# A change to a kernel

A Trainium2 kernel in raw Bass. Each change is traced through the code before it is run; then its result is given, and at the end why.

## The inputs

From the reference program:

~~~python
kernel_name = 'mk_gnn_preln_d1_gnn_r32_c66ab1'
~~~

The reference program's inputs, by name, type and shape:

~~~text
x: float32 [3125, 128]
src: int32 [53125]
dst: int32 [53125]
edge_attr_10: float32 [53125, 10]
edge_attr_4: float32 [53125, 4]
node_vec1: float32 [3125, 1]
L0_gnn_W_sc0: float32 [32, 32]
L0_gnn_W_sc1: float32 [32, 32]
L0_gnn_W_l10: float32 [32, 32]
L0_gnn_W_l11: float32 [32, 32]
L0_gnn_W_l20: float32 [64, 32]
L0_gnn_W_l21: float32 [64, 32]
L0_gnn_W_fc1: float32 [10, 100]
L0_gnn_W_fc2: float32 [100, 128]
~~~

## The kernel

This version passes the check below.

~~~python
import math
from contextlib import ExitStack
import concourse.bass as bass
from concourse import mybir
P = 128
NODES, FEAT, MUL = 3125, 128, 32
EDGES, BASIS, HID = 53125, 10, 100
CHUNKS = -(-NODES // P)
NP = CHUNKS * P
TQ = 4
QE = TQ * P
QUADS = -(-EDGES // QE)
BODY = 8
SLOTS = 8
EARLY = 4
TURNS = QUADS // BODY
TILES = QUADS * TQ
LEAD = 3
SLOTS_C = CHUNKS + LEAD
FLUSH_AT = (1, 4)
LAST_FLUSHED = 2 * TURNS - LEAD
WIN = 42
NK = 4
AHEAD = 7
AGG_CUTS = (0, 24, 50, 76)
LN_EPS = 1e-5
STD_AT = 3
WARM = 12
ROUND_UP = 0.51
assert QUADS % BODY == 0 and SLOTS == BODY and EARLY < AHEAD < SLOTS
C_SELF = math.sin(math.pi / 8) / math.sqrt(MUL)
C_AGG = (math.cos(math.pi / 8) / math.sqrt(2 * MUL) / math.sqrt(16.0)
         / math.sqrt(HID) / math.sqrt(MUL))
C_DOT = C_AGG / math.sqrt(3.0)
C_FC1 = 1.0 / math.sqrt(BASIS)
BATCHES = [(0, 4), (4, 8), (12, 13)]
GROUPS = [(c, min(4, CHUNKS - c)) for c in range(0, CHUNKS, 4)]
COLS = CHUNKS + EARLY * TQ
COL_BATCHES = BATCHES + [(CHUNKS + q * TQ, TQ) for q in range(EARLY)]
COL_GROUPS = GROUPS + [(CHUNKS + q * TQ, TQ) for q in range(EARLY)]
BATCH_OF = [next(i for i, (b, m) in enumerate(COL_BATCHES) if b <= c < b + m) for c, _ in COL_GROUPS]
W_IN, W_SELF, W_AGG, W_DOT = 0, 128, 256, 384
W_COLS = W_DOT + 3 * 64
C_IDENT, C_IOTA = 0, 128
C_DUE = C_IOTA + WIN
C_NODE_W = C_DUE + QUADS
C_ATTR = C_NODE_W + W_COLS
C_FC2 = C_ATTR + SLOTS_C
C_COLS = C_FC2 + P
def edge_conv_program(nc, x, consts, fc1_w, src_idx, dst_tiles, dst_quads,
                      edge_at, lengths, y_table, out):
    f32, i32 = mybir.dt.float32, mybir.dt.int32
    ALU = mybir.AluOpType
    ACT = mybir.ActivationFunctionType
    AX = mybir.AxisListType
    ctx = ExitStack()
    with ctx:
        def sb(name, shape, dt=f32):
            return ctx.enter_context(nc.sbuf_tensor(name, shape, dt))
        def pb(name):
            return ctx.enter_context(nc.psum_tensor(name, [P, 512], f32))
        def sem(name):
            return ctx.enter_context(nc.semaphore(name))
        out_sb = sb("out_sb", [P, SLOTS_C, FEAT])
        x_sb = out_sb[:, LEAD:, :]
        c_sb = sb("c_sb", [P, C_COLS])
        w_sb = c_sb[:, C_NODE_W:C_NODE_W + W_COLS]
        attr_all = c_sb[:, C_ATTR:C_ATTR + SLOTS_C]
        attr_sb = attr_all[:, LEAD:]
        fc2_sb = c_sb[0:HID, C_FC2:C_FC2 + P]
        stats = sb("stats", [P, COLS, 6])
        m_neg = sb("m_neg", [P, COLS])
        m_diff = sb("m_diff", [P, COLS])
        v_sum = sb("v_sum", [P, COLS])
        m_sq = sb("m_sq", [P, COLS])
        var = sb("var", [P, COLS])
        std = sb("std", [P, COLS])
        rstd = sb("rstd", [P, COLS])
        y_scale = sb("y_scale", [P, COLS])
        xn = sb("xn", [P, CHUNKS, FEAT])
        h_t = sb("h_t", [P, CHUNKS, P])
        y_sb = xn
        ones = sb("ones", [P, P])
        fc1_sb = sb("fc1_sb", [BODY * BASIS, BODY, HID])
        len_sb = sb("len_sb", [BODY * BASIS, (TURNS + 1) * QE])
        idx_sb = sb("idx_sb", [P, TILES + AHEAD * TQ], i32)
        idx_now = sb("idx_now", [P, SLOTS, TQ], i32)
        dst_sb = sb("dst_sb", [P, TILES + TQ], i32)
        dst_rel = sb("dst_rel", [P, TILES + TQ])
        ea_sb = sb("ea_sb", [P, TILES + TQ, NK])
        dq_sb = sb("dq_sb", [QUADS, QE], i32)
        q_min = sb("q_min", [QUADS, 1])
        q_max = sb("q_max", [QUADS, 1])
        q_span = sb("q_span", [QUADS, 1])
        diag = sb("diag", [QUADS, 2, QUADS])
        base_row = sb("base_row", [1, 1 + QUADS], i32)
        span_top = sb("span_top", [P, 1])
        rounds_sb = sb("rounds_sb", [P, 1], i32)
        slack = sb("slack", [P, QUADS])
        slack_min = sb("slack_min", [P, 1])
        one_round = sb("one_round", [P, 1])
        complete = sb("complete", [P, 1])
        again = sb("again", [P, 2], i32)
        h_sb = sb("h_sb", [HID, 2, QE])
        y_src = sb("y_src", [P, SLOTS, TQ, FEAT + 1])
        prod = sb("prod", [P, 2, TQ, 2, FEAT])
        sel = sb("sel", [P, 2, TQ, NK, WIN])
        agg = sb("agg", [P, NK, SLOTS_C * P])
        blank = sb("blank", [P, 1, 1])
        stage_sb = sb("stage_sb", [P, NK, P])
        fc1_ps = [pb(f"fc1_ps{i}") for i in range(2)]
        w_ps = [pb(f"w_ps{i}") for i in range(2)]
        agg_ps = [pb(f"agg_ps{i}") for i in range(2)]
        win_ps = pb("win_ps")
        flush_ps = pb("flush_ps")
        y_ps = w_ps + agg_ps
        self_ps = [flush_ps, agg_ps[1]]
        s_x = [sem(f"s_x{i}") for i in range(len(BATCHES))]
        s_const = sem("s_const")
        s_fc = sem("s_fc")
        s_idx = sem("s_idx")
        s_dst = sem("s_dst")
        s_dq = sem("s_dq")
        s_ea = sem("s_ea")
        s_len = sem("s_len")
        s_ones = sem("s_ones")
        s_zero = sem("s_zero")
        s_chain = sem("s_chain")
        s_diag = sem("s_diag")
        s_win = sem("s_win")
        s_rounds = sem("s_rounds")
        s_mean = sem("s_mean")
        s_var = sem("s_var")
        s_std = sem("s_std")
        s_warm = sem("s_warm")
        s_xn = sem("s_xn")
        s_xt = sem("s_xt")
        s_ht = sem("s_ht")
        s_y = sem("s_y")
        s_ysb = sem("s_ysb")
        s_table = sem("s_table")
        s_self = sem("s_self")
        s_skip = sem("s_skip")
        s_wscaled = sem("s_wscaled")
        idx_staged = sem("idx_staged")
        y_free = sem("y_free")
        quads_begun = sem("quads_begun")
        gathered = [sem(f"gathered{j}") for j in range(SLOTS)]
        fc1_done = sem("fc1_done")
        silu_done = sem("silu_done")
        fc2_done = sem("fc2_done")
        sel_done = sem("sel_done")
        prod_a_done = sem("prod_a_done")
        prod_b_done = sem("prod_b_done")
        agg_done = sem("agg_done")
        summed = sem("summed")
        moved = sem("moved")
        s_blank = sem("s_blank")
        s_again = sem("s_again")
        staged = sem("staged")
        stages = sem("stages")
        cleared = sem("cleared")
        mapped = sem("mapped")
        flushed = sem("flushed")
        s_out = sem("s_out")
        all_stored = sem("all_stored")
        ident = c_sb[:, C_IDENT:C_IDENT + P]
        iota = c_sb[:, C_IOTA:C_IOTA + WIN]
        x_rows = x[:, 0:FEAT].rearrange("(c p) f -> p c f", p=P)
        y_early = y_src[:, 0:EARLY, :, :].rearrange("p q t f -> p (q t) f")
        def columns(chunks, c, n):
            if c < CHUNKS:
                return chunks[:, c:c + n, :]
            return y_early[:, c - CHUNKS:c - CHUNKS + n, 0:FEAT]
        y_rows = y_table.rearrange("(c p) f -> p c f", p=P)
        out_rows = out.rearrange("(c p) f -> p c f", p=P)
        def last_chunks(c):
            return nc.s_assert_within(
                c, LEAD, SLOTS_C - 1,
                skip_runtime_bounds_check_because="first + count is SLOTS_C, as both come from one flag")
        def clear_agg(engine, part):
            cuts = [c * P // 4 for c in AGG_CUTS] + [SLOTS_C * P]
            where = agg[:, :, cuts[part]:cuts[part + 1]]
            if part < 2:
                engine.memset(where, 0.0).then_inc(s_zero, 1)
            else:
                engine.memzero(where).then_inc(s_zero, 1)
        block = ctx.enter_context(nc.Block())
        @block.sync
        def _(sp):
            def load_x(i):
                c, n = BATCHES[i]
                sp.dma_start(x_sb[:, c:c + n, :], x_rows[:, c:c + n, :]).then_inc(s_x[i], 16)
            sp.sem_inc(s_out, 16)
            sp.dma_start(idx_sb[:, :], src_idx).then_inc(s_idx, 16)
            load_x(0)
            sp.dma_start(c_sb[:, :], consts).then_inc(s_const, 16)
            load_x(1)
            load_x(2)
            sp.dma_start(dq_sb[:, :], dst_quads).then_inc(s_dq, 16)
            sp.dma_start(dst_sb[:, :], dst_tiles).then_inc(s_dst, 16)
            sp.dma_start(fc1_sb[:, :, :], fc1_w).then_inc(s_fc, 16)
            sp.dma_start(ea_sb[:, :, :], edge_at).then_inc(s_ea, 16)
            sp.dma_start(len_sb[:, :], lengths).then_inc(s_len, 16)
            for g, (c, n) in enumerate(GROUPS):
                sp.wait_ge(s_ysb, g + 1)
                sp.dma_start(y_rows[:, c:c + n, :], y_sb[:, c:c + n, :]).then_inc(s_table, 16)
            sp.wait_ge(s_again, 2)
            rounds = nc.sync.value_load(rounds_sb[0:1, 0:1], min_val=1, max_val=NP)
            first = nc.sync.value_load(again[0:1, 0:1], min_val=LEAD, max_val=LEAD + LAST_FLUSHED)
            count = nc.sync.value_load(again[0:1, 1:2], min_val=CHUNKS - LAST_FLUSHED, max_val=CHUNKS)
            with nc.sync.Fori(0, rounds) as r:
                with nc.sync.Fori(0, TURNS) as b:
                    turn = r * TURNS + b
                    sp.wait_ge(flushed, turn * 2 + 3)
                    sp.wait_ge(s_out, turn * 16 + 16)
                    sp.dma_start(out_rows[:, bass.ds(b * 2, 2), :],
                                 out_sb[:, bass.ds(b * 2, 2), :]).then_inc(s_out, 16)
            stores = rounds * TURNS + 1
            with nc.sync.Fori(0, count) as k:
                sp.wait_ge(flushed, rounds * (TURNS * 2) + k + 2)
                sp.wait_ge(s_out, stores * 16 + k * 16)
                c = last_chunks(first + k)
                sp.dma_start(out_rows[:, bass.ds(c, 1), :],
                             out_sb[:, bass.ds(c, 1), :]).then_inc(s_out, 16)
            sp.wait_ge(s_out, stores * 16 + count * 16)
            sp.sem_inc(all_stored, 1)
        @block.gpsimd
        def _(pool):
            nc.gpsimd.memset(blank[:, :, :], 0.0).then_inc(s_blank, 1)
            clear_agg(nc.gpsimd, 0)
            pool.wait_ge(s_idx, 16)
            for q in range(EARLY):
                for t in range(TQ):
                    pool.indirect_dma_start(
                        y_src[:, q, t, :], None, x[:, :],
                        bass.IndirectOffsetOnAxis(idx_sb[:, q * TQ + t:q * TQ + t + 1], 0),
                    ).then_inc(gathered[q], 16)
            nc.gpsimd.memset(out_sb[:, 0:LEAD, :], 0.0).then_inc(s_blank, 1)
            def gather(j, step):
                pool.wait_ge(idx_staged, step + 1)
                pool.wait_ge(y_free, step + 1)
                pool.sem_inc(quads_begun, 1)
                slot = (j + EARLY) % SLOTS
                for t in range(TQ):
                    pool.indirect_dma_start(
                        y_src[:, slot, t, 0:FEAT], None, y_table[:, :],
                        bass.IndirectOffsetOnAxis(idx_now[:, slot, t:t + 1], 0),
                    ).then_inc(gathered[slot], 16)
            pool.wait_ge(s_rounds, 1)
            rounds = nc.gpsimd.value_load(rounds_sb[0:1, 0:1], min_val=1, max_val=NP)
            pool.wait_ge(s_table, 16 * len(GROUPS))
            with nc.gpsimd.Fori(1, rounds * TURNS) as b:
                for j in range(BODY):
                    gather(j, b * BODY + j)
            for j in range(BODY - EARLY):
                gather(j, rounds * QUADS + j)
        @block.scalar
        def _(act):
            nc.scalar.preload_act_table(ACT.Sqrt)
            clear_agg(nc.scalar, 2)
            def stage(q_col, slot):
                nc.scalar.copy(idx_now[:, slot, :], idx_sb[:, q_col]).then_inc(idx_staged, 1)
            act.wait_ge(s_idx, 16)
            act.sem_inc(idx_staged, BODY)
            for q in range(EARLY, AHEAD):
                stage(slice(q * TQ, (q + 1) * TQ), q)
            def centre(g):
                c, n = COL_GROUPS[g]
                act.wait_ge(s_mean, BATCH_OF[g] + 1)
                for k in range(c, c + n):
                    nc.scalar.activation(columns(xn, k, 1), columns(x_sb, k, 1), ACT.Identity,
                                         bias=m_neg[:, k:k + 1], scale=2.0).then_inc(s_xn, 1)
            def relu(g):
                c, n = COL_GROUPS[g]
                act.wait_ge(s_xt, g + 1)
                nc.scalar.activation(columns(h_t, c, n),
                                     fc1_ps[g % 2][:, 0:n * P].rearrange("p (n f) -> p n f", f=P),
                                     ACT.Relu).then_inc(s_ht, 1)
            def deviations(c, n, count):
                act.wait_ge(s_var, count)
                nc.scalar.activation(std[:, c:c + n], var[:, c:c + n], ACT.Sqrt).then_inc(s_std, 1)
            for g in range(len(COL_GROUPS) + 1):
                if g < len(COL_GROUPS):
                    centre(g)
                if g == STD_AT:
                    deviations(0, CHUNKS, 1)
                if g >= 1:
                    relu(g - 1)
            deviations(CHUNKS, EARLY * TQ, 2)
            def silu(i):
                nc.scalar.activation(h_sb[:, i, :], fc1_ps[i][0:HID, :], ACT.Silu,
                                     scale=C_FC1).then_inc(silu_done, 1)
            act.wait_ge(fc1_done, 1)
            silu(0)
            clear_agg(nc.scalar, 3)
            act.wait_ge(s_rounds, 1)
            rounds = nc.scalar.value_load(rounds_sb[0:1, 0:1], min_val=1, max_val=NP)
            with nc.scalar.Fori(0, rounds) as r:
                with nc.scalar.Fori(0, TURNS) as b:
                    for j in range(BODY):
                        step = r * QUADS + b * BODY + j
                        act.wait_ge(fc1_done, step + 2)
                        silu((j + 1) % 2)
                        act.wait_ge(y_free, step + BODY + AHEAD + 1 - EARLY)
                        stage(bass.ds((b * BODY + j + AHEAD) * TQ, TQ), (j + AHEAD) % SLOTS)
        @block.vector
        def _(dve):
            links = [0]
            def link(ins):
                links[0] += 1
                ins.then_inc(s_chain, 1)
                dve.wait_ge(s_chain, links[0])
            def statistics(i):
                c, n = COL_BATCHES[i]
                if c < CHUNKS:
                    dve.wait_ge(s_x[i], 16)
                else:
                    dve.wait_ge(gathered[(c - CHUNKS) // TQ], 16 * TQ)
                for k in range(c, c + n):
                    last = nc.vector.bn_stats(stats[:, k, :], columns(x_sb, k, 1).rearrange("p o f -> p (o f)"))
                link(last)
                nc.vector.scalar_tensor_tensor(m_neg[:, c:c + n], stats[:, c:c + n, 1], -1.0,
                                               stats[:, c:c + n, 4], ALU.mult,
                                               ALU.subtract).then_inc(s_mean, 1)
            def variances(c, n):
                cs = slice(c, c + n)
                m0, v0, m1, v1 = (stats[:, cs, k] for k in (1, 2, 4, 5))
                nc.vector.tensor_tensor(v_sum[:, cs], v0, v1, ALU.add)
                link(nc.vector.tensor_tensor(m_diff[:, cs], m0, m1, ALU.subtract))
                nc.vector.tensor_scalar(v_sum[:, cs], v_sum[:, cs], 1.0 / FEAT, LN_EPS, ALU.mult, ALU.add)
                link(nc.vector.scalar_tensor_tensor(m_sq[:, cs], m_diff[:, cs], 0.25, m_diff[:, cs],
                                                    ALU.mult, ALU.mult))
                nc.vector.tensor_tensor(var[:, cs], m_sq[:, cs], v_sum[:, cs], ALU.add).then_inc(s_var, 1)
            def scales(c, n, attr_of, count):
                cs = slice(c, c + n)
                dve.wait_ge(s_std, count)
                link(nc.vector.reciprocal(rstd[:, cs], std[:, cs]))
                link(nc.vector.scalar_tensor_tensor(y_scale[:, cs], rstd[:, cs], 0.5, attr_of,
                                                    ALU.mult, ALU.mult))
            def table(g):
                c, n = COL_GROUPS[g]
                dve.wait_ge(s_y, g + 1)
                nc.vector.tensor_tensor(
                    columns(y_sb, c, n), y_ps[g % 4][:, 0:n * P].rearrange("p (c f) -> p c f", f=FEAT),
                    y_scale[:, c:c + n].unsqueeze(2).to_broadcast([P, n, FEAT]), ALU.mult).then_inc(s_ysb, 1)
            nc.vector.memset(ones[:, :], 1.0).then_inc(s_ones, 1)
            clear_agg(nc.vector, 1)
            dve.sem_inc(y_free, BODY + SLOTS - EARLY)
            dve.sem_inc(summed, 1)
            nb, ng = len(BATCHES), len(GROUPS)
            for i in range(nb):
                statistics(i)
            variances(0, CHUNKS)
            dve.wait_ge(s_const, 16)
            nc.vector.tensor_scalar(w_sb[:, W_SELF:W_AGG], w_sb[:, W_SELF:W_AGG], C_SELF, None,
                                    ALU.mult).then_inc(s_wscaled, 1)
            dve.wait_ge(s_dq, 16)
            nc.vector.tensor_reduce(q_min[:, :], dq_sb[:, :], AX.X, ALU.min)
            link(nc.vector.tensor_reduce(q_max[:, :], dq_sb[:, :], AX.X, ALU.max))
            link(nc.vector.tensor_tensor(q_span[:, :], q_max[:, :], q_min[:, :], ALU.subtract))
            for a, ends in enumerate((q_min, q_span)):
                last = nc.vector.tensor_scalar(diag[:, a, :], ident[0:QUADS, 0:QUADS], ends[:, 0:1], None,
                                               ALU.mult)
            last.then_inc(s_diag, 1)
            scales(0, CHUNKS, attr_sb, 1)
            statistics(nb)
            table(0)
            table(1)
            table(2)
            statistics(nb + 1)
            for g in range(3, ng):
                table(g)
            dve.wait_ge(s_win, 1)
            nc.vector.memset(base_row[:, 0:1], 0)
            nc.vector.tensor_scalar(base_row[:, 1:], win_ps[0:1, 0:QUADS], float(LEAD * P), None, ALU.add)
            nc.vector.tensor_tensor(slack[:, :], win_ps[:, 0:QUADS], c_sb[:, C_DUE:C_DUE + QUADS],
                                    ALU.subtract)
            link(nc.vector.tensor_reduce(span_top[:, :], win_ps[:, QUADS:2 * QUADS], AX.X, ALU.max))
            nc.vector.tensor_scalar(rounds_sb[:, :], span_top[:, :], 1.0 / WIN, ROUND_UP,
                                    ALU.mult, ALU.add).then_inc(s_rounds, 1)
            nc.vector.tensor_scalar(one_round[:, :], span_top[:, :], float(WIN), float(LAST_FLUSHED),
                                    ALU.is_lt, ALU.mult)
            link(nc.vector.tensor_reduce(slack_min[:, :], slack[:, :], AX.X, ALU.min))
            link(nc.vector.scalar_tensor_tensor(complete[:, :], slack_min[:, :], 0.0, one_round[:, :],
                                                ALU.is_ge, ALU.mult))
            nc.vector.tensor_scalar(again[:, 0:1], complete[:, :], float(LEAD), None,
                                    ALU.add).then_inc(s_again, 1)
            nc.vector.tensor_scalar(again[:, 1:2], complete[:, :], -1.0, float(CHUNKS), ALU.mult,
                                    ALU.add).then_inc(s_again, 1)
            dve.wait_ge(s_rounds, 1)
            dve.wait_ge(s_again, 2)
            rounds = nc.vector.value_load(rounds_sb[0:1, 0:1], min_val=1, max_val=NP)
            first = nc.vector.value_load(again[0:1, 0:1], min_val=LEAD, max_val=LEAD + LAST_FLUSHED)
            count = nc.vector.value_load(again[0:1, 1:2], min_val=CHUNKS - LAST_FLUSHED, max_val=CHUNKS)
            for q in range(2, EARLY):
                statistics(nb + q)
            variances(CHUNKS, EARLY * TQ)
            dve.wait_ge(s_dst, 16)
            nc.vector.tensor_tensor(
                dst_rel[:, 0:TILES].rearrange("p (q t) -> p q t", t=TQ),
                dst_sb[:, 0:TILES].rearrange("p (q t) -> p q t", t=TQ),
                win_ps[:, 0:QUADS].unsqueeze(2).to_broadcast([P, QUADS, TQ]), ALU.subtract)
            link(nc.vector.tensor_tensor(dst_rel[:, TILES:], dst_sb[:, TILES:],
                                         win_ps[:, 0:1].to_broadcast([P, TQ]), ALU.subtract))
            link(nc.vector.tensor_scalar(dst_rel[:, TILES:], dst_rel[:, TILES:], float(WIN), None,
                                         ALU.subtract))
            nc.vector.tensor_scalar(w_sb[:, W_AGG:W_DOT], w_sb[:, W_AGG:W_DOT], C_AGG, None, ALU.mult)
            for lo, hi, scale in ((0, 32, C_AGG), (32, 64, C_DOT), (64, 128, C_DOT)):
                last = nc.vector.tensor_scalar(w_sb[lo:hi, W_DOT:], w_sb[lo:hi, W_DOT:], scale, None,
                                               ALU.mult)
            last.then_inc(s_wscaled, 1)
            def build_sel(col, i):
                for t in range(TQ):
                    last = nc.vector.scalar_tensor_tensor(
                        sel[:, i, t, :, :],
                        iota.unsqueeze(1).to_broadcast([P, NK, WIN]),
                        dst_rel[:, bass.ds(col + t, 1)],
                        ea_sb[:, bass.ds(col + t, 1), :].rearrange("p o k -> p (o k)").unsqueeze(2)
                        .to_broadcast([P, NK, WIN]),
                        ALU.is_equal, ALU.mult)
                last.then_inc(sel_done, 1)
            dve.wait_ge(s_ea, 16)
            build_sel(0, 0)
            scales(CHUNKS, EARLY * TQ, y_early[:, :, FEAT], 2)
            for q in range(EARLY):
                table(ng + q)
            for g, (c, n) in enumerate(GROUPS):
                dve.wait_ge(s_self, g + 1)
                ps = self_ps[g % 2]
                for k in range(n):
                    last = nc.vector.scalar_tensor_tensor(
                        x_sb[:, c + k, :], ps[:, k * P:(k + 1) * P], y_scale[:, c + k:c + k + 1],
                        x_sb[:, c + k, :], ALU.mult, ALU.add)
                last.then_inc(s_skip, 1)
            dve.wait_ge(s_skip, len(GROUPS))
            nc.vector.memset(agg_ps[1][:, 0:NK * WIN], 0.0).then_inc(agg_done, 1)
            dve.wait_ge(s_zero, 4)
            dve.wait_ge(s_ysb, ng + EARLY)
            def add_sums(base, i, step):
                dve.wait_ge(agg_done, step + 1)
                dve.wait_ge(summed, step + 1)
                here = agg[:, :, bass.ds(base, WIN)]
                nc.vector.tensor_tensor(
                    here, here, agg_ps[i][:, 0:NK * WIN].rearrange("p (k n) -> p k n", k=NK),
                    ALU.add).then_inc(summed, 1)
            def stage(c, n, adds):
                dve.wait_ge(mapped, n)
                dve.wait_ge(summed, adds)
                dve.sem_inc(stages, 1)
                nc.vector.tensor_copy(stage_sb[:, :, :], agg[:, :, bass.ds(c * P, P)]).then_inc(staged, 1)
                dve.wait_ge(staged, n)
                dve.sem_inc(stages, 1)
                nc.vector.tensor_copy(agg[:, :, bass.ds(c * P, P)],
                                      blank[:, :, :].to_broadcast([P, NK, P])).then_inc(cleared, 1)
                dve.wait_ge(cleared, n)
            def to_output(c, n, turn):
                dve.wait_ge(mapped, n + 1)
                dve.wait_ge(flushed, n)
                dve.wait_ge(s_out, turn * 16 + 16)
                nc.vector.scalar_tensor_tensor(
                    out_sb[:, bass.ds(c, 1), :].rearrange("p o f -> p (o f)"), flush_ps[:, 0:P],
                    attr_all[:, bass.ds(c, 1)], out_sb[:, bass.ds(c, 1), :].rearrange("p o f -> p (o f)"),
                    ALU.mult, ALU.add).then_inc(flushed, 1)
            dve.sem_inc(mapped, 1)
            dve.sem_inc(flushed, 1)
            dve.wait_ge(s_blank, 2)
            with nc.vector.Fori(0, rounds) as r:
                with nc.vector.Fori(0, TURNS) as b:
                    turn = r * TURNS + b
                    for j in range(BODY):
                        i = j % 2
                        quad = b * BODY + j
                        step = r * QUADS + quad
                        base = nc.vector.value_load(base_row[0:1, bass.ds(quad, 1)],
                                                    min_val=0, max_val=SLOTS_C * P - WIN)
                        dve.wait_ge(fc2_done, step + 1)
                        dve.wait_ge(gathered[j], turn * (16 * TQ) + 16 * TQ)
                        w = w_ps[i][:, :].rearrange("p (t k u) -> p t k u", t=TQ, k=4)
                        y = y_src[:, j, :, 0:FEAT].rearrange("p t (k u) -> p t k u", k=4)
                        pr = prod[:, i, :, :, :].rearrange("p t a (k u) -> p t a k u", k=4)
                        nc.vector.tensor_tensor(
                            pr[:, :, :, 0, :], w[:, :, 0:2, :],
                            y[:, :, 0:1, :].to_broadcast([P, TQ, 2, MUL]), ALU.mult)
                        nc.vector.tensor_tensor(
                            pr[:, :, 0, 1:4, :], w[:, :, 2:3, :].to_broadcast([P, TQ, 3, MUL]),
                            y[:, :, 1:4, :], ALU.mult).then_inc(prod_a_done, 1)
                        nc.vector.tensor_tensor(
                            pr[:, :, 1, 1:4, :], w[:, :, 3:4, :].to_broadcast([P, TQ, 3, MUL]),
                            y[:, :, 1:4, :], ALU.mult).then_inc(prod_b_done, 1)
                        add_sums(base, 1 - i, step)
                        build_sel((quad + 1) * TQ, (j + 1) % 2)
                        dve.wait_ge(prod_b_done, step + 1)
                        dve.sem_inc(y_free, 1)
                        for k, at in enumerate(FLUSH_AT):
                            n = turn * 2 + k + 1
                            if j == at:
                                stage(b * 2 + k, n, step + 2)
                            if j == at + 2:
                                to_output(b * 2 + k, n, turn)
                dve.wait_ge(sel_done, (r + 1) * QUADS + 1)
                nc.vector.tensor_scalar(dst_rel[:, :], dst_rel[:, :], float(WIN), None,
                                        ALU.subtract).then_inc(moved, 1)
                nc.vector.tensor_copy(base_row[:, 0:1], base_row[:, QUADS:]).then_inc(moved, 1)
                dve.wait_ge(moved, r * 3 + 2)
                nc.vector.tensor_scalar(base_row[:, 1:], base_row[:, 1:], float(WIN), float(SLOTS_C * P - WIN),
                                        ALU.add, ALU.min).then_inc(moved, 1)
                dve.wait_ge(moved, r * 3 + 3)
            base = nc.vector.value_load(base_row[0:1, 0:1], min_val=0, max_val=SLOTS_C * P - WIN)
            add_sums(base, (QUADS - 1) % 2, rounds * QUADS)
            with nc.vector.Fori(0, count) as k:
                n = rounds * (TURNS * 2) + k + 1
                c = last_chunks(first + k)
                stage(c, n, rounds * QUADS + 2)
                to_output(c, n, rounds * TURNS)
        @block.tensor
        def _(pe):
            pe.wait_ge(s_ones, 1)
            for _ in range(WARM):
                last = nc.tensor.matmul(win_ps[:, 0:P], ones[:, :], ones[:, :], start=True, stop=True)
            last.then_inc(s_warm, 1)
            pe.wait_ge(s_const, 16)
            ng = len(COL_GROUPS)
            for g in range(ng + 1):
                if g < ng:
                    c, n = COL_GROUPS[g]
                    if g >= 2:
                        pe.wait_ge(s_ht, g - 1)
                    for k in range(n):
                        pe.wait_ge(s_xn, c + k + 1)
                        last = nc.tensor.transpose(fc1_ps[g % 2][:, k * P:(k + 1) * P],
                                                   columns(xn, c + k, 1).rearrange("p o f -> p (o f)"),
                                                   ident)
                    last.then_inc(s_xt, 1)
                if g:
                    c, n = COL_GROUPS[g - 1]
                    pe.wait_ge(s_ht, g)
                    if g >= 5:
                        pe.wait_ge(s_ysb, g - 4)
                    for k in range(n):
                        last = nc.tensor.matmul(y_ps[(g - 1) % 4][:, k * P:(k + 1) * P],
                                                columns(h_t, c + k, 1).rearrange("p o f -> p (o f)"),
                                                w_sb[:, W_IN:W_IN + P], start=True, stop=True)
                    last.then_inc(s_y, 1)
                if g == len(GROUPS):
                    pe.wait_ge(s_diag, 1)
                    pe.wait_ge(s_warm, 1)
                    nc.tensor.matmul(win_ps[:, 0:2 * QUADS], ones[0:QUADS, :],
                                     diag[:, :, :].rearrange("q a n -> q (a n)"),
                                     start=True, stop=True).then_inc(s_win, 1)
            def fc1(col, group, i):
                nc.tensor.matmul(fc1_ps[i][0:HID, :], fc1_sb[:, group, :], len_sb[:, col],
                                 start=True, stop=True).then_inc(fc1_done, 1)
            def fc2(i):
                for t in range(TQ):
                    last = nc.tensor.matmul(w_ps[i][:, t * P:(t + 1) * P], h_sb[:, i, t * P:(t + 1) * P],
                                            fc2_sb[:, :], start=True, stop=True)
                last.then_inc(fc2_done, 1)
            pe.wait_ge(s_wscaled, 2)
            pe.wait_ge(s_again, 2)
            rounds = nc.tensor.value_load(rounds_sb[0:1, 0:1], min_val=1, max_val=NP)
            count = nc.tensor.value_load(again[0:1, 1:2], min_val=CHUNKS - LAST_FLUSHED, max_val=CHUNKS)
            pe.wait_ge(s_wscaled, 1)
            ng = len(GROUPS)
            for g, (c, n) in enumerate(GROUPS):
                if g == 1:
                    pe.wait_ge(s_ysb, ng + 1)
                if g >= 2:
                    pe.wait_ge(s_skip, g - 1)
                ps = self_ps[g % 2]
                for k in range(n):
                    last = nc.tensor.matmul(ps[:, k * P:(k + 1) * P], h_t[:, c + k, :],
                                            w_sb[:, W_SELF:W_SELF + P], start=True, stop=True)
                last.then_inc(s_self, 1)
                if g == 0:
                    pe.wait_ge(s_fc, 16)
                    pe.wait_ge(s_len, 16)
                    pe.wait_ge(s_ht, ng + EARLY)
                    fc1(slice(0, QE), 0, 0)
                    fc1(slice(0, QE), 1, 1)
                if g == 1:
                    pe.wait_ge(s_ysb, ng + EARLY)
                    pe.wait_ge(silu_done, 1)
                    fc2(0)
            pe.wait_ge(s_skip, ng)
            def linear(n):
                pe.wait_ge(staged, n)
                pe.wait_ge(flushed, n)
                o = flush_ps[:, 0:P]
                nc.tensor.matmul(o, stage_sb[:, 0, :], w_sb[:, W_AGG:W_AGG + P], start=True, stop=False)
                for d in range(3):
                    cols = o.rearrange("p (k u) -> p k u", k=4)[:, 0:d + 2:d + 1, :]
                    wd = w_sb[:, W_DOT + 64 * d:W_DOT + 64 * (d + 1)].rearrange("p (k u) -> p k u", k=2)
                    last = nc.tensor.matmul(cols, stage_sb[:, 1 + d, :], wd, start=False, stop=(d == 2))
                last.then_inc(mapped, 1)
            with nc.tensor.Fori(0, rounds) as r:
                with nc.tensor.Fori(0, TURNS) as b:
                    for j in range(BODY):
                        i = j % 2
                        step = r * QUADS + b * BODY + j
                        pe.wait_ge(silu_done, step + 2)
                        fc2((j + 1) % 2)
                        fc1(bass.ds((b + (j + 2) // BODY) * QE, QE), (j + 2) % BODY, i)
                        pe.wait_ge(sel_done, step + 1)
                        pe.wait_ge(prod_a_done, step + 1)
                        for t in range(TQ):
                            nc.tensor.matmul(agg_ps[i][:, 0:WIN], prod[:, i, t, 0, :], sel[:, i, t, 0, :],
                                             start=(t == 0), stop=(t == TQ - 1))
                        pe.wait_ge(prod_b_done, step + 1)
                        for t in range(TQ):
                            last = nc.tensor.matmul(agg_ps[i][:, WIN:NK * WIN], prod[:, i, t, 1, :],
                                                    sel[:, i, t, 1:NK, :].rearrange("p k n -> p (k n)"),
                                                    start=(t == 0), stop=(t == TQ - 1))
                        last.then_inc(agg_done, 1)
                        for k, at in enumerate(FLUSH_AT):
                            if j == at + 1:
                                linear((r * TURNS + b) * 2 + k + 1)
            with nc.tensor.Fori(0, count) as k:
                linear(rounds * (TURNS * 2) + k + 1)
def kernel(x, src, dst, edge_attr_10, edge_attr_4, node_vec1, L0_gnn_W_sc0, L0_gnn_W_sc1,
           L0_gnn_W_l10, L0_gnn_W_l11, L0_gnn_W_l20, L0_gnn_W_l21, L0_gnn_W_fc1, L0_gnn_W_fc2):
    import numpy as np
    import concourse.bacc as bacc
    from concourse.bass_utils import run_bass_kernel_spmd
    f = np.float32
    def by_direction(a):
        v = a[:, MUL:].reshape(-1, MUL, 3).transpose(0, 2, 1).reshape(-1, 3 * MUL)
        return np.concatenate([a[:, :MUL], v], axis=1)
    def padded(a, rows):
        o = np.zeros((rows,) + a.shape[1:], a.dtype)
        o[:a.shape[0]] = a
        return o
    def blocks(w0, w1):
        o = np.zeros((FEAT, FEAT), f)
        for k, w in enumerate((w0, w1, w1, w1)):
            o[k * MUL:(k + 1) * MUL, k * MUL:(k + 1) * MUL] = w
        return o
    x, src, dst = np.asarray(x), np.asarray(src), np.asarray(dst)
    ea, lens = np.asarray(edge_attr_4), np.asarray(edge_attr_10)
    w20, w21 = np.asarray(L0_gnn_W_l20), np.asarray(L0_gnn_W_l21)
    E = QUADS * QE
    consts = np.zeros((P, C_COLS), f)
    node_w = consts[:, C_NODE_W:C_NODE_W + W_COLS]
    node_w[:, W_IN:W_IN + P] = blocks(L0_gnn_W_l10, L0_gnn_W_l11)
    node_w[:, W_SELF:W_SELF + P] = blocks(L0_gnn_W_sc0, L0_gnn_W_sc1)
    node_w[:, W_AGG:W_AGG + P] = blocks(w20[:MUL], w21[MUL:])
    for d in range(3):
        c = W_DOT + 64 * d
        node_w[MUL * (d + 1):MUL * (d + 2), c:c + MUL] = w20[MUL:]
        node_w[:MUL, c + MUL:c + 2 * MUL] = w21[:MUL]
    consts[:, C_ATTR + LEAD:C_ATTR + SLOTS_C] = padded(np.asarray(node_vec1), NP).reshape(CHUNKS, P).T
    consts[:HID, C_FC2:C_FC2 + P] = L0_gnn_W_fc2
    consts[:, C_IDENT:C_IDENT + P] = np.eye(P, dtype=f)
    consts[:, C_IOTA:C_IOTA + WIN] = np.arange(WIN, dtype=f)
    for turn in range(TURNS):
        for k, at in enumerate(FLUSH_AT):
            consts[:, C_DUE + turn * BODY + at:C_DUE + QUADS] = max(0, (turn * 2 + k + 1 - LEAD) * P)
    fc1_w = np.zeros((BODY, BASIS, BODY, HID), f)
    for j in range(BODY):
        fc1_w[j, :, j] = L0_gnn_W_fc1
    def tiles(a, extra):
        t = a.reshape((TILES, P) + a.shape[1:])
        t = t.transpose((1, 0) + tuple(range(2, t.ndim)))
        return np.concatenate([t, t[:, :extra]], axis=1)
    src_p = padded(src, E)
    dst_p = np.concatenate([dst, np.repeat(dst[-1:], E - EDGES)])
    len_p = padded(lens, E).reshape(TURNS, BODY, QE, BASIS).transpose(1, 3, 0, 2).reshape(
        BODY * BASIS, TURNS * QE)
    arrays = {
        "x": np.concatenate([by_direction(padded(x, NP)), padded(np.asarray(node_vec1), NP)], axis=1),
        "consts": consts,
        "fc1_w": fc1_w.reshape(BODY * BASIS, BODY, HID),
        "src_idx": tiles(src_p, AHEAD * TQ),
        "dst_tiles": tiles(dst_p, TQ),
        "dst_quads": dst_p.reshape(QUADS, QE),
        "edge_at": tiles(padded(ea, E), TQ),
        "lengths": np.concatenate([len_p, len_p[:, :QE]], axis=1),
    }
    arrays = {f"{k}_dram": np.ascontiguousarray(a) for k, a in arrays.items()}
    nc = bacc.Bacc("TRN2", target_bir_lowering=False, num_devices=1)
    args = [nc.dram_tensor(k, a.shape, mybir.dt.from_np(a.dtype), kind="ExternalInput").ap()
            for k, a in arrays.items()]
    y_table = nc.dram_tensor("y_table", (NP, FEAT), mybir.dt.float32, kind="Internal").ap()
    out = nc.dram_tensor("out_dram", (SLOTS_C * P, FEAT), mybir.dt.float32, kind="ExternalOutput").ap()
    edge_conv_program(nc, *args, y_table, out)
    o = run_bass_kernel_spmd(nc, [arrays], core_ids=[0]).results[0]["out_dram"][LEAD * P:LEAD * P + NODES]
    v = o[:, MUL:].reshape(NODES, 3, MUL).transpose(0, 2, 1).reshape(NODES, 3 * MUL)
    return np.concatenate([o[:, :MUL], v], axis=1)
~~~

## The check

Each version is built for the chip and then run in the instruction-level simulator with its race detector on. The run must end, and the outputs must be finite and agree with the reference within bounds. A version can fail by a data race, a semaphore race, a deadlock, NaN or inf, wrong values, a read of memory that it has not written, or a refusal by the build. The simulator fills memory that was never written with NaN and refuses most reads of bytes that still belong to an earlier tile.

## Change 1, to the kernel above

~~~diff
--- before.py
+++ after.py
@@ -24,6 +24,7 @@
 AHEAD = 7
 AGG_CUTS = (0, 24, 50, 76)
 LN_EPS = 1e-5
+LEN_CUTS = (0, 2, 6, 10)
 STD_AT = 3
 WARM = 12
 ROUND_UP = 0.51
@@ -41,10 +42,11 @@
 BATCH_OF = [next(i for i, (b, m) in enumerate(COL_BATCHES) if b <= c < b + m) for c, _ in COL_GROUPS]
 W_IN, W_SELF, W_AGG, W_DOT = 0, 128, 256, 384
 W_COLS = W_DOT + 3 * 64
-C_IDENT, C_IOTA = 0, 128
+C_IDENT, C_NODE_W = 0, 128
+C_FIRST = C_NODE_W + W_SELF
+C_IOTA = C_NODE_W + W_COLS
 C_DUE = C_IOTA + WIN
-C_NODE_W = C_DUE + QUADS
-C_ATTR = C_NODE_W + W_COLS
+C_ATTR = C_DUE + QUADS
 C_FC2 = C_ATTR + SLOTS_C
 C_COLS = C_FC2 + P
 def edge_conv_program(nc, x, consts, fc1_w, src_idx, dst_tiles, dst_quads,
@@ -116,12 +118,14 @@
         y_ps = w_ps + agg_ps
         self_ps = [flush_ps, agg_ps[1]]
         s_x = [sem(f"s_x{i}") for i in range(len(BATCHES))]
+        s_first = sem("s_first")
         s_const = sem("s_const")
         s_fc = sem("s_fc")
         s_idx = sem("s_idx")
         s_dst = sem("s_dst")
         s_dq = sem("s_dq")
         s_ea = sem("s_ea")
+        s_len_first = sem("s_len_first")
         s_len = sem("s_len")
         s_ones = sem("s_ones")
         s_zero = sem("s_zero")
@@ -191,20 +195,26 @@
             def load_x(i):
                 c, n = BATCHES[i]
                 sp.dma_start(x_sb[:, c:c + n, :], x_rows[:, c:c + n, :]).then_inc(s_x[i], 16)
+            def load_lengths(i):
+                cols = slice(LEN_CUTS[i] * QE, (LEN_CUTS + (TURNS + 1,))[i + 1] * QE)
+                sp.dma_start(len_sb[:, cols], lengths[:, cols]).then_inc(s_len if i else s_len_first, 16)
             sp.sem_inc(s_out, 16)
             sp.dma_start(idx_sb[:, :], src_idx).then_inc(s_idx, 16)
             load_x(0)
-            sp.dma_start(c_sb[:, :], consts).then_inc(s_const, 16)
+            sp.dma_start(c_sb[:, 0:C_FIRST], consts[:, 0:C_FIRST]).then_inc(s_first, 16)
             load_x(1)
             load_x(2)
+            sp.dma_start(c_sb[:, C_FIRST:], consts[:, C_FIRST:]).then_inc(s_const, 16)
             sp.dma_start(dq_sb[:, :], dst_quads).then_inc(s_dq, 16)
             sp.dma_start(dst_sb[:, :], dst_tiles).then_inc(s_dst, 16)
             sp.dma_start(fc1_sb[:, :, :], fc1_w).then_inc(s_fc, 16)
-            sp.dma_start(ea_sb[:, :, :], edge_at).then_inc(s_ea, 16)
-            sp.dma_start(len_sb[:, :], lengths).then_inc(s_len, 16)
+            load_lengths(0)
             for g, (c, n) in enumerate(GROUPS):
                 sp.wait_ge(s_ysb, g + 1)
                 sp.dma_start(y_rows[:, c:c + n, :], y_sb[:, c:c + n, :]).then_inc(s_table, 16)
+            sp.dma_start(ea_sb[:, :, :], edge_at).then_inc(s_ea, 16)
+            for i in range(1, len(LEN_CUTS)):
+                load_lengths(i)
             sp.wait_ge(s_again, 2)
             rounds = nc.sync.value_load(rounds_sb[0:1, 0:1], min_val=1, max_val=NP)
             first = nc.sync.value_load(again[0:1, 0:1], min_val=LEAD, max_val=LEAD + LAST_FLUSHED)
@@ -280,13 +290,16 @@
             def deviations(c, n, count):
                 act.wait_ge(s_var, count)
                 nc.scalar.activation(std[:, c:c + n], var[:, c:c + n], ACT.Sqrt).then_inc(s_std, 1)
-            for g in range(len(COL_GROUPS) + 1):
-                if g < len(COL_GROUPS):
-                    centre(g)
+            for g in range(len(GROUPS)):
+                centre(g)
                 if g == STD_AT:
                     deviations(0, CHUNKS, 1)
                 if g >= 1:
                     relu(g - 1)
+            relu(len(GROUPS) - 1)
+            for g in range(len(GROUPS), len(COL_GROUPS)):
+                centre(g)
+                relu(g)
             deviations(CHUNKS, EARLY * TQ, 2)
             def silu(i):
                 nc.scalar.activation(h_sb[:, i, :], fc1_ps[i][0:HID, :], ACT.Silu,
@@ -364,12 +377,13 @@
                                                ALU.mult)
             last.then_inc(s_diag, 1)
             scales(0, CHUNKS, attr_sb, 1)
-            statistics(nb)
             table(0)
             table(1)
-            table(2)
+            statistics(nb)
+            for g in range(2, ng - 2):
+                table(g)
             statistics(nb + 1)
-            for g in range(3, ng):
+            for g in range(ng - 2, ng):
                 table(g)
             dve.wait_ge(s_win, 1)
             nc.vector.memset(base_row[:, 0:1], 0)
@@ -420,11 +434,11 @@
                         .to_broadcast([P, NK, WIN]),
                         ALU.is_equal, ALU.mult)
                 last.then_inc(sel_done, 1)
-            dve.wait_ge(s_ea, 16)
-            build_sel(0, 0)
             scales(CHUNKS, EARLY * TQ, y_early[:, :, FEAT], 2)
             for q in range(EARLY):
                 table(ng + q)
+            dve.wait_ge(s_ea, 16)
+            build_sel(0, 0)
             for g, (c, n) in enumerate(GROUPS):
                 dve.wait_ge(s_self, g + 1)
                 ps = self_ps[g % 2]
@@ -519,35 +533,40 @@
             for _ in range(WARM):
                 last = nc.tensor.matmul(win_ps[:, 0:P], ones[:, :], ones[:, :], start=True, stop=True)
             last.then_inc(s_warm, 1)
-            pe.wait_ge(s_const, 16)
+            pe.wait_ge(s_first, 16)
             ng = len(COL_GROUPS)
-            for g in range(ng + 1):
-                if g < ng:
-                    c, n = COL_GROUPS[g]
-                    if g >= 2:
-                        pe.wait_ge(s_ht, g - 1)
-                    for k in range(n):
-                        pe.wait_ge(s_xn, c + k + 1)
-                        last = nc.tensor.transpose(fc1_ps[g % 2][:, k * P:(k + 1) * P],
-                                                   columns(xn, c + k, 1).rearrange("p o f -> p (o f)"),
-                                                   ident)
-                    last.then_inc(s_xt, 1)
+            def transposes(g):
+                c, n = COL_GROUPS[g]
+                if g >= 2:
+                    pe.wait_ge(s_ht, g - 1)
+                for k in range(n):
+                    pe.wait_ge(s_xn, c + k + 1)
+                    last = nc.tensor.transpose(fc1_ps[g % 2][:, k * P:(k + 1) * P],
+                                               columns(xn, c + k, 1).rearrange("p o f -> p (o f)"), ident)
+                last.then_inc(s_xt, 1)
+            def maps(g):
+                c, n = COL_GROUPS[g]
+                pe.wait_ge(s_ht, g + 1)
+                if g >= 4:
+                    pe.wait_ge(s_ysb, g - 3)
+                for k in range(n):
+                    last = nc.tensor.matmul(y_ps[g % 4][:, k * P:(k + 1) * P],
+                                            columns(h_t, c + k, 1).rearrange("p o f -> p (o f)"),
+                                            w_sb[:, W_IN:W_IN + P], start=True, stop=True)
+                last.then_inc(s_y, 1)
+            for g in range(len(GROUPS)):
+                transposes(g)
                 if g:
-                    c, n = COL_GROUPS[g - 1]
-                    pe.wait_ge(s_ht, g)
-                    if g >= 5:
-                        pe.wait_ge(s_ysb, g - 4)
-                    for k in range(n):
-                        last = nc.tensor.matmul(y_ps[(g - 1) % 4][:, k * P:(k + 1) * P],
-                                                columns(h_t, c + k, 1).rearrange("p o f -> p (o f)"),
-                                                w_sb[:, W_IN:W_IN + P], start=True, stop=True)
-                    last.then_inc(s_y, 1)
-                if g == len(GROUPS):
-                    pe.wait_ge(s_diag, 1)
-                    pe.wait_ge(s_warm, 1)
-                    nc.tensor.matmul(win_ps[:, 0:2 * QUADS], ones[0:QUADS, :],
-                                     diag[:, :, :].rearrange("q a n -> q (a n)"),
-                                     start=True, stop=True).then_inc(s_win, 1)
+                    maps(g - 1)
+            maps(len(GROUPS) - 1)
+            pe.wait_ge(s_diag, 1)
+            pe.wait_ge(s_warm, 1)
+            nc.tensor.matmul(win_ps[:, 0:2 * QUADS], ones[0:QUADS, :],
+                             diag[:, :, :].rearrange("q a n -> q (a n)"),
+                             start=True, stop=True).then_inc(s_win, 1)
+            for g in range(len(GROUPS), ng):
+                transposes(g)
+                maps(g)
             def fc1(col, group, i):
                 nc.tensor.matmul(fc1_ps[i][0:HID, :], fc1_sb[:, group, :], len_sb[:, col],
                                  start=True, stop=True).then_inc(fc1_done, 1)
@@ -574,7 +593,7 @@
                 last.then_inc(s_self, 1)
                 if g == 0:
                     pe.wait_ge(s_fc, 16)
-                    pe.wait_ge(s_len, 16)
+                    pe.wait_ge(s_len_first, 16)
                     pe.wait_ge(s_ht, ng + EARLY)
                     fc1(slice(0, QE), 0, 0)
                     fc1(slice(0, QE), 1, 1)
@@ -593,6 +612,7 @@
                     wd = w_sb[:, W_DOT + 64 * d:W_DOT + 64 * (d + 1)].rearrange("p (k u) -> p k u", k=2)
                     last = nc.tensor.matmul(cols, stage_sb[:, 1 + d, :], wd, start=False, stop=(d == 2))
                 last.then_inc(mapped, 1)
+            pe.wait_ge(s_len, 16 * (len(LEN_CUTS) - 1))
             with nc.tensor.Fori(0, rounds) as r:
                 with nc.tensor.Fori(0, TURNS) as b:
                     for j in range(BODY):
~~~

### Trace

**Step 1. The hunks in order.**
- Constants: `LEN_CUTS = (0, 2, 6, 10)`. The column map of `c_sb` is reordered: `C_IDENT` 0, `C_NODE_W` 128, `C_FIRST` 256, `C_IOTA` 704, `C_DUE` 746, `C_ATTR` 850, `C_FC2` 878, `C_COLS` 1006.
- Semaphores: new `s_first` and `s_len_first`.
- SP: the constants load is split in two (`s_first`, `s_const`). The lengths load is split in four (`s_len_first`, then three on `s_len`). `ea_sb` and the later lengths move behind the table stores.
- ScalarE: the column loop is split, node groups first, then each early group as centre and relu.
- VectorE: `statistics(nb)` moves after `table(1)`, `statistics(nb + 1)` after `table(4)`, and `build_sel(0, 0)` with its `s_ea` wait after the early tables.
- TensorE: the wait ahead of the transposes becomes `s_first`; the loop becomes `transposes` and `maps`, with the window matmul between node and early groups. `fc1` waits on `s_len_first`, and `s_len` at 48 is waited before the main loop.

**Step 2. Numbers.** CHUNKS is 25, QUADS 104, TURNS 13. GROUPS has 7 entries (six of 4 chunks, one of 1) and COL_GROUPS has 11. The column widths are 128 + 576 + 42 + 104 + 28 + 128 = 1006, the same total as before, so SBUF does not grow. The host fills `consts` through the same names, so device and host layouts agree.

**Step 3. Lengths pieces.** Do the four slices cover `len_sb`? The cuts extended by TURNS + 1 = 14 give column ranges 0:2, 2:6, 6:10 and 10:14 in units of 512, which is the full width 14·512. The two early `fc1` calls read `slice(0, QE)`, inside the first piece, after `pe.wait_ge(s_len_first, 16)`. The loop begins after `pe.wait_ge(s_len, 16 * (len(LEN_CUTS) - 1))`, which is 48. Three DMAs share `s_len`, but only the full sum is waited, so no partial count is trusted. At b = 12, j = 7 the column is (12 + 1)·512, the last block, which has arrived.

**Step 4. SP order against deadlock.** SP now holds `ea_sb` until `s_ysb` reaches 7. Does VectorE need `s_ea` before then? Tables 0 to 6 precede `dve.wait_ge(s_ea, 16)`, so no. PE needs `s_fc` and `s_len_first`, both issued before the stores. PE's 48 on `s_len` needs only that SP passes `s_ysb` 7. That closes without a cycle.

**Step 5. ScalarE and TensorE order, node groups.** At g = 0, `centre(0)` feeds `transposes(0)`. At g = 1, `centre(1)`, `relu(0)`, then `transposes(1)` and `maps(0)`. At g = 3, ScalarE runs `centre(3)`, `deviations` and `relu(2)`; PE's `transposes(3)` needs `s_ht` 2, which `relu(1)` gave on the preceding trip. At g = 6, `maps(5)` needs `s_ysb` 2 (`table(1)`); `maps(6)` follows and needs `s_ysb` 3 and `s_ht` 7. `relu(6)` is issued before `centre(7)`, so it does not depend on the early gathers. `table(2)` sits behind `statistics(nb)`, which needs only `gathered[0]` from Pool. No cycle here.

**Step 6. Window matmul and early groups.** The window matmul needs `s_diag`, which VectorE raises before any table. VectorE's `s_win` wait comes after table 6, and PE reaches the matmul right after `maps(6)`. Early statistics 2 and 3 follow on VectorE and feed `centre(9)` and `centre(10)`. `maps(7)` to `maps(10)` need `s_ysb` 4 to 7, all of them node tables. `deviations(CHUNKS, ...)` needs `s_var` 2, which VectorE gives before `scales(CHUNKS, ...)` waits on `s_std` 2. That chain ends.

**Step 7. PSUM reuse.** `fc1_ps[g % 2]` is overwritten by `transposes(g)` after `s_ht` g - 1, which is `relu(g - 2)`, its last reader. `y_ps[g % 4]` is overwritten after `s_ysb` g - 3, which is `table(g - 4)`. `self_ps[1]` is `agg_ps[1]` = `y_ps[3]`, last read by `table(7)`; `pe.wait_ge(s_ysb, ng + 1)` waits for 8. `fc2(0)` writes `w_ps[0]` after `s_ysb` 11. All are guarded.

**Step 8. Moved `build_sel(0, 0)`.** It reads `dst_rel`, written before two `link` calls, `iota`, covered by `s_const`, and `ea_sb`, covered by its own wait. `sel[:, 0]` has no reader before `sel_done` 1. Nothing opens.

**Step 9. The split constants, reader by reader.** The first DMA writes columns 0:256 (`ident` and `W_IN`) under `s_first`; the second writes 256:1006 under `s_const`.
- PE transposes read `ident` and the maps read `W_IN`, after `pe.wait_ge(s_first, 16)`: covered.
- PE reads `W_SELF`, `W_AGG`, `W_DOT` and `fc2_sb` after `s_wscaled` 2, which VectorE raises after waiting on `s_const`: covered.
- VectorE reads `attr_sb`, `C_DUE`, `iota` and `W_SELF` after `s_const`: covered.
- VectorE also runs `tensor_scalar(diag[:, a, :], ident[0:QUADS, 0:QUADS], ends[:, 0:1], ...)`. This reads columns 0:104, which belong to the first DMA.

**Step 10. Is that last read ordered behind `s_first`?** VectorE's waits up to there are `s_x[0..2]`, `s_chain`, `s_const` and `s_dq`. None is `s_first`. Could another engine carry it? Only PE waits on `s_first`, and VectorE's first wait on anything downstream of PE is `dve.wait_ge(s_y, 1)` in `table(0)`, after `diag`. The `s_std` wait in `scales` is also later, and depends on `s_var` alone. SP issues the two loads with no wait between them. Before the change, the single `s_const` covered `ident`.

**Step 11. Does queue order help?** The Trainium skill's DMA page says completion is not FIFO per issuing engine, and that a dependent access needs the first DMA's own semaphore. The same page says a semaphore increment lands after earlier writes from its SDMA engine. With 128 partitions both loads would use all 16 engines, so on silicon `s_const` at 16 may well imply the first load landed. That is a property of matching shapes, not an order stated in the program. A detector that follows semaphores sees a DMA write of `c_sb[:, 0:256]` and a VectorE read of `ident` with no edge between them. Whether it credits the shared queue is not shown.

**Step 12. Weighing.** Deadlock, bank reuse, lengths and layout close. The remaining fault is the unordered pair in step 10: the load under `s_first` and VectorE's read of `ident` for `diag`. Values would probably still be right, since the small load is issued well ahead of `s_const` and `s_dq`; the expected report is therefore a data race on `c_sb`. A pass remains possible if the detector treats loads of one queue as completing in order.

Verdict before the run: it fails with a data race (chance of passing: 30 in 100).

### Result

The version passed the check.

## Why change 1 passed

A near version failed with a semaphore race:

~~~text
SemaphoreRace: PE (I-1936) waits for semaphore $110 s_len >= 16, which can be met by SP (I-62) (incremented it to 16) and also by SP (I-80) (incremented it to 64): on hardware the wait may pass after either.
~~~

From that version to this one:

~~~diff
--- before.py
+++ after.py
@@ -126,4 +126,5 @@
         s_dq = sem("s_dq")
         s_ea = sem("s_ea")
+        s_len_first = sem("s_len_first")
         s_len = sem("s_len")
         s_ones = sem("s_ones")
@@ -197,5 +198,5 @@
             def load_lengths(i):
                 cols = slice(LEN_CUTS[i] * QE, (LEN_CUTS + (TURNS + 1,))[i + 1] * QE)
-                sp.dma_start(len_sb[:, cols], lengths[:, cols]).then_inc(s_len, 16)
+                sp.dma_start(len_sb[:, cols], lengths[:, cols]).then_inc(s_len if i else s_len_first, 16)
             sp.sem_inc(s_out, 16)
             sp.dma_start(idx_sb[:, :], src_idx).then_inc(s_idx, 16)
@@ -434,9 +435,9 @@
                         ALU.is_equal, ALU.mult)
                 last.then_inc(sel_done, 1)
-            dve.wait_ge(s_ea, 16)
-            build_sel(0, 0)
             scales(CHUNKS, EARLY * TQ, y_early[:, :, FEAT], 2)
             for q in range(EARLY):
                 table(ng + q)
+            dve.wait_ge(s_ea, 16)
+            build_sel(0, 0)
             for g, (c, n) in enumerate(GROUPS):
                 dve.wait_ge(s_self, g + 1)
@@ -593,5 +594,5 @@
                 if g == 0:
                     pe.wait_ge(s_fc, 16)
-                    pe.wait_ge(s_len, 16)
+                    pe.wait_ge(s_len_first, 16)
                     pe.wait_ge(s_ht, ng + EARLY)
                     fc1(slice(0, QE), 0, 0)
@@ -612,5 +613,5 @@
                     last = nc.tensor.matmul(cols, stage_sb[:, 1 + d, :], wd, start=False, stop=(d == 2))
                 last.then_inc(mapped, 1)
-            pe.wait_ge(s_len, 16 * len(LEN_CUTS))
+            pe.wait_ge(s_len, 16 * (len(LEN_CUTS) - 1))
             with nc.tensor.Fori(0, rounds) as r:
                 with nc.tensor.Fori(0, TURNS) as b:
~~~

The most exposed new access is VectorE's `ident[0:QUADS, 0:QUADS]` in `diag`: its bytes come under `s_first`, yet of the two loads' semaphores VectorE waits only on `s_const`.

SP issues the `c_sb[:, 0:C_FIRST]` load before the `c_sb[:, C_FIRST:]` load. Both have 128 partitions, so by the Trainium skill's DMA page both run on all 16 engines. The same page says an engine's semaphore increment lands only after every earlier write from that engine. The full 16 of `dve.wait_ge(s_const, 16)` therefore also covers the first load. That the detector credits this order is likely; only the clean run suggests it.

The other exposed place is the split lengths load. In the near version all four pieces incremented `s_len`, and PE's early wait was `s_len >= 16`. The message names that wait (I-1936) and says it can be met by I-62, which took the count to 16, and also by I-80, which took it to 64. Those are likely the first and last pieces. This version gives piece 0 its own `s_len_first`, and PE waits on that before `fc1`. The other three share `s_len`, whose only wait is for their full sum, `16 * (len(LEN_CUTS) - 1)` = 48, so no partial count is used. The rule comes from the message, and the DMA page gives the same warning for shared semaphores.

On a chip. No chip run of this version is shown, and a pass in the simulator leaves that open.

The trace in hindsight. Steps 11 and 12 went wrong. Step 10 was right that no program edge ties `ident` to `s_first`. It was wrong that `s_std` depends on `s_var` alone and that `s_y` is VectorE's first wait downstream of PE: ScalarE runs `deviations(0, CHUNKS, 1)` after `relu(0)` and `relu(1)`, which wait on `s_xt` from PE, and `scales` waits on `s_std` before `table(0)`. That wait still comes after `diag`, so the step's conclusion stands. Step 11 then cited "completion is not FIFO per issuing engine" as if it covered this pair. The page's example is a later k = 1 DMA after an earlier k = 16 one. Here both loads are 128 partitions wide, k = 16, and the strongly ordered increment on each engine covers the earlier load.

Step 11 had that fact and dismissed it as "a property of matching shapes". The shapes are printed: `c_sb[:, 0:C_FIRST]` and `c_sb[:, C_FIRST:]`, issued in that order by SP. It also stretched to a compute read the page's advice for a DMA that reads what an earlier DMA wrote.

The race ranked in step 12 is thus absent from the passing version on the page's account. Step 3's reading of `s_len` at 48 was correct, and the near version's failure confirms that place as a real risk.

To carry over. When one load is split into several, give any piece that is waited on early its own semaphore, and wait on a shared one only for the full sum, unless each increment that the wait does not count is ordered after the wait or after the increments that it counts. A reader that waits only for the later piece's full count is covered if the same engine issues both loads, the earlier piece first, and both use the same DMA engines, as here.
